# A change to a kernel

A Trainium2 kernel in Tile for eight cores. Each change is traced through the code before it is run; then its result is given, and at the end why.

## The inputs

From the reference program:

~~~python
kernel_name = 'mk_decoder_postln_d1_seqx_r8_ac1edb'
~~~

The reference program's inputs, by name, type and shape, before any split over the cores:

~~~text
x: bfloat16 [32, 128, 128]
ctx_1024: bfloat16 [32, 128, 128]
L0_attn_Wq: bfloat16 [128, 1024]
L0_attn_Wk: bfloat16 [128, 1024]
L0_attn_Wv: bfloat16 [128, 1024]
L0_attn_Wo: bfloat16 [1024, 128]
L0_attn_betas: bfloat16 [1, 16, 1, 64]
L0_xattn_Wq: bfloat16 [128, 128]
L0_xattn_Wk: bfloat16 [128, 128]
L0_xattn_Wv: bfloat16 [128, 128]
L0_ffn_Wg: bfloat16 [128, 8]
L0_ffn_bg: bfloat16 [8]
L0_ffn_W1: bfloat16 [8, 128, 512]
L0_ffn_b1: bfloat16 [8, 512]
L0_ffn_W2: bfloat16 [8, 512, 128]
L0_ffn_b2: bfloat16 [8, 128]
~~~

## The kernel

This version passes the check below.

~~~python
import numpy as np
import concourse.bass as bass
from concourse import mybir
F32 = mybir.dt.float32
BF = mybir.dt.bfloat16
FH = mybir.dt.float16
ALU = mybir.AluOpType
ACTF = mybir.ActivationFunctionType
AX = mybir.AxisListType
PSB = {"ps0": 3, "ps1": 4}
FILL = 0
def input_shard_spec():
    return {
        "x": (("core_a", "core_b", "hbm"), None, None),
        "ctx_1024": (("core_a", "core_b", "hbm"), None, None),
    }
def _tables():
    pos = np.arange(128.0)
    sv = (np.arange(0, 128, 2) + 0.4 * 128) / (1.4 * 128)
    sc = sv[None, :] ** (pos / 512.0)[:, None]
    fr = 1.0 / 10000.0 ** (np.arange(64) / 64.0)
    si, co = np.sin(pos[:, None] * fr), np.cos(pos[:, None] * fr)
    dup = lambda t: np.repeat(t, 2, axis=-1).T
    d = pos[None, :] - pos[:, None]
    dec = np.where(d >= 0, 0.96875 ** np.maximum(d, 0), 0.0)
    perm = np.concatenate([np.arange(0, 128, 2), np.arange(1, 128, 2)])
    return np.concatenate(
        [np.eye(128), dup(co * sc)[:, perm], dup(si * sc)[:, perm], dup(co / sc), dup(si / sc), dec[:, perm], np.eye(128) - 1.0 / 128], axis=1
    ).astype(np.float32)
def kernel(tc, ins, outs):
    nc = tc.nc
    V, A, G, PE, SP = nc.vector, nc.scalar, nc.gpsimd, nc.tensor, nc.sync
    out = outs[0]
    x, ctx = ins["x"], ins["ctx_1024"]
    tabs = nc.inline_tensor(_tables())
    vscr = nc.dram_tensor("vscr", [4, 128, 1024], FH)
    pools = [tc.sbuf_pool(name="const", bufs=1), tc.sbuf_pool(name="work", bufs=2), tc.psum_pool(name="ps", bufs=4)]
    with pools[0] as cp, pools[1] as wp, pools[2] as pp:
        def ct(shape, dt, name):
            return cp.tile(shape, dt, name=name, tag=name)
        cur = [0]
        lastpe = [None]
        def wt(shape, dt, name, bufs=1):
            name = "%s_%d" % (name, cur[0])
            return wp.tile(shape, dt, name=name, tag=name, bufs=bufs)
        def mm(*a, **k):
            lastpe[0] = PE.matmul(*a, **k)
            return lastpe[0]
        def ps(shape, dt=F32, which=None):
            t = "ps%d" % (cur[0] if which is None else which)
            return pp.tile(shape, dt, name=t, tag=t, bufs=PSB[t])
        bank = pp.tile([128, 512], F32, name="bank", tag="bank", bufs=1)
        x_sb = ct([128, 4, 128], BF, "x_sb")
        SP.dma_start(out=x_sb[:], in_=x.rearrange("b t d -> t b d"))
        wk = ct([128, 1024], BF, "wk")
        A.dma_start(out=wk[:], in_=ins["L0_attn_Wk"][:, :])
        wq = ct([128, 1024], BF, "wq")
        SP.dma_start(out=wq[:], in_=ins["L0_attn_Wq"][:, :])
        wv = ct([128, 1024], BF, "wv")
        A.dma_start(out=wv[:], in_=ins["L0_attn_Wv"][:, :])
        betr = ct([128, 8, 64], BF, "betr")
        betT = ct([128, 16], BF, "betT")
        bview = ins["L0_attn_betas"][:, :, :, :].rearrange("a (h f) b v -> f (a b h) v", f=2)
        for f in range(2):
            SP.dma_start(out=betr[64 * f:64 * f + 64], in_=bview[f].unsqueeze(0).to_broadcast([64, 8, 64]))
        for c in range(2):
            SP.dma_start(out=betT[64 * c:64 * c + 64, :], in_=ins["L0_attn_betas"][:, :, :, :].rearrange("a h b v -> v (a b h)"))
        idb = ct([128, 128], BF, "idb")
        G.memset(idb[:], 1.0)
        G.affine_select(out=idb[:], in_=idb[:], pattern=[[-1, 128]], compare_op=ALU.is_equal, fill=0.0, base=0, channel_multiplier=1)
        sel = ct([128, 2], FH, "sel")
        G.memset(sel[:], 0.0)
        G.memset(sel[0:64, 0:1], 1.0)
        G.memset(sel[64:128, 1:2], 1.0)
        mhalf = ct([128, 2], F32, "mhalf")
        G.memset(mhalf[:], -0.5)
        io8 = ct([128, 8], F32, "io8")
        G.iota(io8[:], pattern=[[-1, 8]], base=8, channel_multiplier=0, allow_small_or_imprecise_dtypes=True)
        b2p = ct([128, 128], BF, "b2p")
        G.memset(b2p[:], 0.0)
        mk = [ct([128, 2, 128], BF, "mk%d" % e) for e in range(2)]
        for e in range(2):
            G.memset(mk[e][:], 0.0)
            G.memset(mk[e][:, :, 8:9], 1.0)
        x2h = [ct([128, 2, 128], BF, "x2h%d" % e) for e in range(2)]
        for e in range(2):
            G.memset(x2h[e][:, :, 0:1], 1.0)
        wz = ct([128, 256], BF, "wz")
        V.memset(wz[:], 0.0)
        def fill(n):
            for k in range(n):
                mm(bank[:, 256:512], lhsT=wz[:, 0:128], rhs=wz[:], start=True, stop=True)
        fill(10)
        warm = ct([128, 1], F32, "warm")
        A.activation(out=warm[:], in_=mhalf[:, 0:1], func=ACTF.Exp)
        xT = ct([128, 4, 128], BF, "xT")
        p = ps([128, 4, 128], BF)
        for b in range(4):
            PE.transpose(p[:, b, :], x_sb[:, b, :], idb[:])
        V.tensor_copy(out=xT[:], in_=p[:])
        V2 = [ct([128, 2, 16, 64], FH, "V2%d" % e) for e in range(2)]
        Vs = [ct([128, 2, 16, 64], FH, "Vs%d" % e) for e in range(2)]
        omg = ct([128, 8, 64], FH, "omg")
        gT = ct([128, 16], F32, "gT")
        L = {}
        def late_loads():
            L["ctx"] = ct([128, 4, 128], BF, "ctx_sb")
            SP.dma_start(out=L["ctx"][:], in_=ctx.rearrange("b t d -> t b d"))
            xw = L["xw"] = ct([128, 3, 128], BF, "xw")
            for i, n in enumerate(["Wq", "Wk", "Wv"]):
                SP.dma_start(out=xw[:, i, :], in_=ins["L0_xattn_" + n][:, :])
            tb = L["tb"] = ct([128, 7, 128], F32, "tb")
            SP.dma_start(out=tb[:], in_=tabs[:, :].rearrange("p (i n) -> p i n", i=7))
            wo = L["wo"] = ct([128, 16, 128], BF, "wo")
            for c in range(2):
                SP.dma_start(out=wo[64 * c:64 * c + 64, :, :], in_=ins["L0_attn_Wo"][:, :].rearrange("(j v) d -> v j d", v=64))
            wg = L["wg"] = ct([128, 8], BF, "wg")
            SP.dma_start(out=wg[:], in_=ins["L0_ffn_Wg"][:, :])
            bgb = L["bgb"] = ct([128, 8], BF, "bgb")
            SP.dma_start(out=bgb[:], in_=ins["L0_ffn_bg"][:].partition_broadcast(128))
            SP.dma_start(out=b2p[0:8, :], in_=ins["L0_ffn_b2"][:, :])
        def late_loads2():
            w1b = L["w1b"] = ct([128, 8, 512], BF, "w1b")
            SP.dma_start(out=w1b[:], in_=ins["L0_ffn_W1"][:, 0, :].unsqueeze(0).to_broadcast([128, 8, 512]))
            w1 = L["w1"] = ct([128, 8, 512], BF, "w1")
            SP.dma_start(out=w1[:], in_=ins["L0_ffn_W1"][:, :, :].rearrange("e d h -> d e h"))
            w2 = L["w2"] = ct([128, 8, 4, 128], BF, "w2")
            for e8 in range(8):
                SP.dma_start(out=w2[:, e8], in_=ins["L0_ffn_W2"][e8].rearrange("(c p) d -> p c d", p=128))
        def wprep():
            for q in range(8):
                G.tensor_tensor(out=L["w1"][:, q], in0=L["w1"][:, q], in1=L["w1b"][:, q], op=ALU.subtract)
            SP.dma_start(out=L["w1"][0:1], in_=ins["L0_ffn_b1"][:, :].unsqueeze(0))
        def gates():
            A.activation(out=gT[:], in_=betT[:], func=ACTF.Tanh, scale=0.5)
            A.activation(out=omg[:], in_=betr[:], func=ACTF.Tanh, scale=0.5)
            V.tensor_scalar(out=gT[:], in0=gT[:], scalar1=0.5, scalar2=0.5, op0=ALU.mult, op1=ALU.add)
            V.tensor_scalar(out=omg[:], in0=omg[:], scalar1=-0.5, scalar2=0.5, op0=ALU.mult, op1=ALU.add)
        def vproj(e):
            for c in range(2):
                b = 2 * c + e
                vsb = wt([128, 1024], FH, "vsb%d" % c)
                for hf in range(2):
                    pvv = ps([128, 512])
                    mm(pvv[:], lhsT=xT[:, b, :], rhs=wv[:, hf * 512:(hf + 1) * 512], start=True, stop=True)
                    A.copy(out=vsb[:, hf * 512:(hf + 1) * 512], in_=pvv[:])
                SP.dma_start(out=vscr[b], in_=vsb[:])
                L["vload"] = SP.dma_start(out=V2[e][:, c], in_=vscr[b].rearrange("t f -> (t f)").rearrange("(u p v) -> p u v", p=128, v=64))
                yield
        def vscale(e):
            for c in range(2):
                for n in range(2):
                    L["vs"] = G.tensor_tensor(out=Vs[e][:, c, n * 8:n * 8 + 8], in0=V2[e][:, c, n * 8:n * 8 + 8], in1=omg[:], op=ALU.mult)
        def xkv():
            xw, tb = L["xw"], L["tb"]
            cT = ct([128, 4, 128], BF, "cT")
            p = ps([128, 4, 128], BF)
            for b in range(4):
                PE.transpose(p[:, b, :], L["ctx"][:, b, :], idb[:])
            A.copy(out=cT[:], in_=p[:])
            yield
            wqr = ct([128, 2, 128], F32, "wqr")
            G.tensor_copy(out=wqr[:, 0, :], in_=xw[:, 0, :])
            wkr = ct([128, 128], BF, "wkr")
            for src, dst in ((xw[:, 0, :], wqr[:, 1, :]), (xw[:, 1, :], wkr[:])):
                s2 = src.rearrange("p (i two) -> p i two", two=2)
                d2 = dst.rearrange("p (i two) -> p i two", two=2)
                G.tensor_scalar(out=d2[:, :, 0], in0=s2[:, :, 1], scalar1=-1.0, scalar2=None, op0=ALU.mult)
                G.tensor_copy(out=d2[:, :, 1], in_=s2[:, :, 0])
            wqf = L["wqf"] = ct([128, 2, 128], F32, "wqf")
            pw = ps([128, 256])
            mm(pw[:], lhsT=tb[:, 6, :], rhs=wqr[:].rearrange("p i d -> p (i d)"), start=True, stop=True)
            A.copy(out=wqf[:].rearrange("p i d -> p (i d)"), in_=pw[:])
            wgf = L["wgf"] = ct([128, 8], F32, "wgf")
            G.tensor_copy(out=wgf[:], in_=L["wg"][:])
            bgf = L["bgf"] = ct([128, 8], F32, "bgf")
            G.tensor_copy(out=bgf[:], in_=L["bgb"][:])
            yield
            khT = L["khT"] = ct([128, 4, 128], F32, "khT")
            cf = cT[:].rearrange("p b t -> p (b t)")
            pks = wt([128, 2, 4, 128], F32, "pks")
            for i, w in enumerate((xw[:, 1, :], wkr[:])):
                pk = ps([128, 512])
                mm(pk[:], lhsT=w, rhs=cf, start=True, stop=True)
                A.copy(out=pks[:, i].rearrange("p b t -> p (b t)"), in_=pk[:])
            yield
            tmpk = wt([128, 4, 128], F32, "tmpk")
            G.tensor_tensor(out=khT[:], in0=pks[:, 0], in1=tb[:, 3, :].unsqueeze(1).to_broadcast([128, 4, 128]), op=ALU.mult)
            G.tensor_tensor(out=tmpk[:], in0=pks[:, 1], in1=tb[:, 4, :].unsqueeze(1).to_broadcast([128, 4, 128]), op=ALU.mult)
            G.tensor_tensor(out=khT[:], in0=khT[:], in1=tmpk[:], op=ALU.add)
            vh = L["vh"] = ct([128, 4, 128], F32, "vh")
            pv = ps([128, 4, 128])
            for b in range(4):
                mm(pv[:, b, :], lhsT=cT[:, b, :], rhs=xw[:, 2, :], start=True, stop=True)
            A.copy(out=vh[:], in_=pv[:])
            yield
        fl = lambda t: t[:].rearrange("p t j -> p (t j)")
        S = [dict(), dict()]
        marks = []
        def unit(t, c, u, f):
            o = u * 128 + f * 64
            return t[64 * c:64 * c + 64, o:o + 64]
        def a_proj(e):
            d = S[e]
            T = d["T"] = {}
            d["sk"] = wt([128, 2048], FH, "sk")
            d["sq"] = wt([128, 2048], FH, "sq")
            E = {}
            for nm, W in (("q", wq), ("k", wk)):
                T[nm] = wt([128, 128, 16], FH, nm + "T")
                for g in range(4):
                    p = ps([128, 4, 128])
                    for jj in range(4):
                        j = g * 4 + jj
                        for c in range(2):
                            mm(p[64 * c:64 * c + 64, jj, :], lhsT=W[:, j * 64:(j + 1) * 64], rhs=xT[:, 2 * c + e, :], start=True, stop=True)
                    o = T[nm][:, :, g * 4:(g + 1) * 4].rearrange("p t j -> p j t")
                    if g != 2:
                        d["lastE"] = A.copy(out=o, in_=p[:])
                    else:
                        d["lastT"] = V.tensor_copy(out=o, in_=p[:])
                    if g % 2:
                        yield
            yield from a_elu(e, "q", d["sq"])
        def a_elu(e, nm, dst):
            d = S[e]
            E = wt([128, 2048], BF, nm + "e")
            t = fl(d["T"][nm])
            for o in range(0, 2048, 1024):
                os_ = slice(o, o + 1024)
                A.activation(out=E[:, os_], in_=t[:, os_], func=ACTF.Exp)
                V.tensor_scalar(out=dst[:, os_], in0=t[:, os_], scalar1=0.0, scalar2=None, op0=ALU.max)
                V.tensor_scalar(out=E[:, os_], in0=E[:, os_], scalar1=1.0, scalar2=None, op0=ALU.min)
                add = G if nm == "k" else V
                add.tensor_tensor(out=dst[:, os_], in0=E[:, os_], in1=dst[:, os_], op=ALU.add)
                if nm == "k":
                    s3 = dst[:, os_].rearrange("p (u s) -> p u s", s=64)
                    G.tensor_tensor(out=s3[:, :, 0:32], in0=s3[:, :, 0:32], in1=s3[:, :, 32:64], op=ALU.add)
                yield
        def a_zc(e):
            d = S[e]
            s3 = d["sk"][:].rearrange("p (u s) -> p u s", s=64)
            t1 = s3
            V.tensor_tensor(out=t1[:, :, 0:16], in0=t1[:, :, 0:16], in1=t1[:, :, 16:32], op=ALU.add)
            zc = wt([128, 2, 16], F32, "zc")
            V.tensor_reduce(out=zc[:].rearrange("p n h -> p (n h)"), in_=t1[:, :, 0:16], op=ALU.add, axis=AX.X)
            V.tensor_tensor(out=zc[:, 1, :], in0=zc[:, 0, :], in1=zc[:, 1, :], op=ALU.add)
            V.reciprocal(out=zc[:], in_=zc[:])
            rz = d["rz"] = wt([128, 16, 2], F32, "rz")
            V.tensor_tensor(out=rz[:].rearrange("p (n h) f -> p n (h f)", n=2), in0=zc[:], in1=gT[:].unsqueeze(1).to_broadcast([128, 2, 16]), op=ALU.mult)
        def a_sqn(e, n):
            d = S[e]
            sq = d["sq"]
            if n == 0:
                d["sqn"] = wt([128, 2048], FH, "sqn")
                d["A0"] = wt([128, 2, 16, 64], FH, "A0")
                d["A1"] = wt([128, 2, 8, 64], FH, "A1")
            sqn = d["sqn"]
            pz = ps([128, 8, 2])
            for h in range(8):
                u = n * 8 + h
                for f in range(2):
                    mm(pz[64 * f:64 * f + 64, h, :], lhsT=sq[:, u * 128 + f * 64:u * 128 + f * 64 + 64], rhs=sel[:], start=True, stop=True)
            rsb = wt([128, 8, 2], BF, "rsqb%d" % n)
            with nc.allow_low_precision(reason="rounded once, as a copy would"):
                V.reciprocal(out=rsb[:], in_=pz[:])
            yield
            for hh in range(2):
                p = ps([128, 4, 128])
                for h in range(4):
                    for c in range(2):
                        mm(p[64 * c:64 * c + 64, h, :], lhsT=rsb[:, hh * 4 + h, c:c + 1].to_broadcast([128, 64]), rhs=idb[:], start=True, stop=True)
                o = n * 1024 + hh * 512
                rb = p[:].rearrange("p h s -> p (h s)")
                if e == 1:
                    rb = wt([128, 512], FH, "rb%d" % hh)[:]
                    A.copy(out=rb, in_=p[:].rearrange("p h s -> p (h s)"))
                V.tensor_tensor(out=sqn[:, o:o + 512], in0=sq[:, o:o + 512], in1=rb, op=ALU.mult)
                yield
        def a_lin(e, n):
            d = S[e]
            sq, sqn = d["sq"], d["sqn"]
            for k in range(n + 1):
                p = [ps([128, 8, 64]) for c in range(2)]
                for h in range(8):
                    for c in range(2):
                        for f in range(2):
                            mm(p[c][64 * f:64 * f + 64, h, :], lhsT=unit(sq, c, (n - k) * 8 + h, f), rhs=unit(sqn, c, n * 8 + h, f), start=True, stop=True)
                for c in range(2):
                    A.copy(out=d["A1"][:, c] if k else d["A0"][:, c, n * 8:n * 8 + 8], in_=p[c][:])
                yield
        def a_exp(e, n):
            d = S[e]
            qf, kf = fl(d["T"]["q"]), fl(d["T"]["k"])
            if n == 0:
                d["P"] = [[wt([128, 8, 64], FH, "P%d%d" % (c, m)) for m in range(2)] for c in range(2)]
            nms = []
            p = [ps([128, 8, 64]) for c in range(2)]
            for h in range(8):
                for c in range(2):
                    for f in range(2):
                        mm(p[c][64 * f:64 * f + 64, h, :], lhsT=unit(qf, c, n * 8 + h, f), rhs=unit(kf, c, n * 8 + h, f), start=True, stop=True)
            for c in range(2):
                nm = wt([128, 8], BF, "nm%d%d" % (c, n))
                V.tensor_reduce(out=nm[:], in_=p[c][:], op=ALU.max, axis=AX.X, negate=True)
                nms.append(nm)
            yield
            p2 = [ps([128, 8, 64]) for c in range(2)]
            for h in range(8):
                for c in range(2):
                    for f in range(2):
                        mm(p2[c][64 * f:64 * f + 64, h, :], lhsT=unit(kf, c, n * 8 + h, f), rhs=unit(qf, c, n * 8 + h, f), start=(h == 0), stop=False, skip_group_check=True)
            for c in range(2):
                for h in range(8):
                    for f in range(2):
                        mm(p2[c][64 * f:64 * f + 64, h, :], lhsT=nms[c][:, h:h + 1].to_broadcast([128, 64]), rhs=idb[:, 64 * f:64 * f + 64], start=False, stop=True, skip_group_check=True)
                d["lastexp"] = A.activation(out=d["P"][c][n][:], in_=p2[c][:], func=ACTF.Exp, scale=0.125)
            yield
        def a_norm(e, n):
            d = S[e]
            pz = ps([128, 8, 2])
            for c in range(2):
                for h in range(8):
                    mm(pz[64 * c:64 * c + 64, h, :], lhsT=d["P"][c][n][:, h, :], rhs=sel[:], start=True, stop=True)
            rzs = wt([128, 8, 2], FH, "rzs%d" % n)
            with nc.allow_low_precision(reason="rounded once, as a copy would"):
                V.reciprocal(out=rzs[:], in_=pz[:])
            yield
            for c in range(2):
                p = ps([128, 8, 64])
                for h in range(8):
                    for f in range(2):
                        mm(p[64 * f:64 * f + 64, h, :], lhsT=rzs[:, h, f:f + 1].to_broadcast([128, 64]), rhs=idb[:, 64 * c:64 * c + 64], start=True, stop=True)
                rb = p[:]
                if e == 1:
                    rb = wt([128, 8, 64], FH, "rp%d" % c)[:]
                    A.copy(out=rb, in_=p[:])
                V.tensor_tensor(out=d["P"][c][n][:], in0=d["P"][c][n][:], in1=rb, op=ALU.mult)
                yield
        def a_out(e, n):
            d = S[e]
            P, A0, A1 = d["P"], d["A0"], d["A1"]
            if n == 0:
                d["soft"] = wt([128, 16, 128], FH, "qe")
                d["lin"] = wt([128, 16, 128], FH, "ke")
            def ov(t, f):
                return t[:].rearrange("p j (n u f l) -> p n f u l j", n=2, f=2, l=4)[:, n, f]
            def sp4(t):
                return t[:].rearrange("p u (l j) -> p u l j", l=4)
            def fs(f):
                return slice(64 * f, 64 * f + 64)
            pn = [ps([128, 8, 64]) for f in range(2)]
            for h in range(8):
                for f in range(2):
                    for c in range(2):
                        mm(pn[f][64 * c:64 * c + 64, h, :], lhsT=Vs[e][fs(f), c, n * 8 + h, :], rhs=P[c][n][fs(f), h, :], start=True, stop=True)
            for f in range(2):
                A.copy(out=ov(d["soft"], f), in_=sp4(pn[f]))
            yield
            pl = [ps([128, 8, 64]) for f in range(2)]
            for h in range(8):
                for k in range(n, -1, -1):
                    for f in range(2):
                        for c in range(2):
                            mm(pl[f][64 * c:64 * c + 64, h, :], lhsT=V2[e][fs(f), c, (n - k) * 8 + h, :], rhs=A1[fs(f), c, h, :] if k else A0[fs(f), c, n * 8 + h, :], start=(k == n), stop=(k == 0))
            for f in range(2):
                V.tensor_tensor(out=ov(d["lin"], f), in0=sp4(pl[f]), in1=d["rz"][:, n * 8:n * 8 + 8, f].unsqueeze(2).unsqueeze(3).to_broadcast([128, 8, 4, 16]), op=ALU.mult)
            yield
        def a_wo(e):
            d = S[e]
            rT = d["rT"] = wt([128, 2, 2, 64], F32, "rT")
            po = [ps([128, 128]) for c in range(2)]
            for i, t in enumerate((d["soft"], d["lin"])):
                for j in range(16):
                    for c in range(2):
                        mm(po[c][:], lhsT=L["wo"][64 * c:64 * c + 64, j, :], rhs=t[64 * c:64 * c + 64, j, :], start=(j == 0 and i == 0), stop=(j == 15 and i == 1))
            for c in range(2):
                V.tensor_tensor(out=rT[:, :, c, :], in0=po[c][:].rearrange("p (q i) -> p i q", i=2), in1=xT[:, 2 * c + e, :].rearrange("p (q i) -> p i q", i=2), op=ALU.add)
            yield
        def stats(src, pfx):
            ag = wt([128, 2, 2], F32, pfx + "ag")
            for c in range(2):
                st = wt([128, 6], F32, pfx + "st%d" % c)
                V.bn_stats(out=st[:], in_=src[:, c, :])
                V.bn_aggr(out=ag[:, c, :], in_=st[:])
            rs = wt([128, 2], F32, pfx + "rs")
            V.tensor_scalar(out=rs[:], in0=ag[:, :, 1], scalar1=1e-5, scalar2=None, op0=ALU.add)
            i = G.tensor_tensor(out=rs[:], in0=rs[:], in1=mhalf[:], op=ALU.pow)
            return ag, rs, i
        def norm(dst, src, ag, rs, c, lo=0):
            V.tensor_scalar(out=dst[:, c, lo:], in0=src[:, c, lo:], scalar1=ag[:, c, 0:1], scalar2=rs[:, c:c + 1], op0=ALU.subtract, op1=ALU.mult)
        def anorm(dst, src, ag, rs, cs, name):
            nb = wt([128, 2], F32, name)
            V.scalar_tensor_tensor(out=nb[:], in0=ag[:, :, 0], scalar=-1.0, in1=rs[:], op0=ALU.mult, op1=ALU.mult)
            for c in cs:
                A.activation(out=dst[:, c, :], in_=src[:, c, :], func=ACTF.Identity, scale=rs[:, c:c + 1], bias=nb[:, c:c + 1])
        def f_xattn(e):
            d = S[e]
            tb, rT = L["tb"], d["rT"]
            idf = tb[:, 0, :]
            def tab(k):
                return tb[:, k, :].rearrange("p (i q) -> p i q", i=2).unsqueeze(2).to_broadcast([128, 2, 2, 64])
            def v4(t):
                return t.rearrange("p (i c q) -> p i c q", i=2, c=2)
            pq = ps([128, 2, 256])
            for i in range(2):
                mm(pq[:, i, :], lhsT=L["wqf"][:, i, :], rhs=rT[:].rearrange("p i c q -> p (i c q)"), start=True, stop=True)
            qh = wt([128, 2, 2, 64], F32, "qh")
            tq = wt([128, 2, 2, 64], F32, "tq")
            V.tensor_tensor(out=qh[:], in0=v4(pq[:, 0, :]), in1=tab(1), op=ALU.mult)
            V.tensor_tensor(out=tq[:], in0=v4(pq[:, 1, :]), in1=tab(2), op=ALU.mult)
            yield
            pc = ps([128, 2, 2, 64])
            for c in range(2):
                for i, q in enumerate((qh, tq)):
                    mm(pc[:, c], lhsT=L["khT"][:, 2 * c + e, :], rhs=q[:, :, c, :], start=(i == 0), stop=(i == 1))
            scT = wt([128, 2, 2, 64], F32, "scT")
            V.tensor_tensor(out=scT[:], in0=pc[:].rearrange("p c i q -> p i c q"), in1=tab(5), op=ALU.mult)
            yield
            pr = ps([128, 2, 128])
            for i in range(2):
                PE.transpose(pr[:, i, :], rT[:, i].rearrange("p c q -> p (c q)"), idf)
            ag, rs, _ = stats(pr, "a")
            x1 = wt([128, 2, 128], F32, "x1")
            for i in range(2):
                norm(x1, pr, ag, rs, i)
            px = ps([128, 2, 128])
            for i in range(2):
                for c in range(2):
                    mm(px[64 * c:64 * c + 64, i, :], lhsT=scT[:, i, c, :], rhs=L["vh"][:, 2 * c + e, :], start=True, stop=True)
            t = wt([128, 2, 128], F32, "res")
            for i in range(2):
                V.scalar_tensor_tensor(out=t[:, i, :], in0=px[:, i, :], scalar=rs[:, i:i + 1], in1=x1[:, i, :], op0=ALU.mult, op1=ALU.add)
            yield
            ag, rs, d["lnpow"] = stats(t, "b")
            x2 = d["x2"] = ct([128, 2, 128], F32, "x2%d" % e)
            for c in range(2):
                norm(x2h[e], t, ag, rs, c, 1)
            p = ps([128, 2, 128], BF)
            for c in range(2):
                PE.transpose(p[:, c, :], x2h[e][:, c, :], idb[:])
            x2b = d["x2b"] = ct([128, 256], BF, "x2b%d" % e)
            V.tensor_copy(out=x2b[:], in_=p[:].rearrange("p c t -> p (c t)"))
            anorm(x2, t, ag, rs, (0, 1), "nb")
            yield
        def f_gate(e):
            d = S[e]
            x2 = d["x2"]
            pt = ps([128, 2, 128])
            for c in range(2):
                PE.transpose(pt[:, c, :], x2[:, c, :], L["tb"][:, 0, :])
            x2f = wt([128, 2, 128], F32, "x2f")
            A.copy(out=x2f[:], in_=pt[:])
            yield
            pg = ps([128, 2, 8])
            for c in range(2):
                mm(pg[:, c, :], lhsT=x2f[:, c, :], rhs=L["wgf"][:], start=True, stop=True)
            lg = d["lg"] = wt([128, 2, 8], F32, "lg")
            V.tensor_tensor(out=lg[:], in0=pg[:], in1=L["bgf"][:].unsqueeze(1).to_broadcast([128, 2, 8]), op=ALU.add)
            lm = wt([128, 2], F32, "lm")
            V.tensor_reduce(out=lm[:], in_=lg[:], op=ALU.max, axis=AX.X)
            V.tensor_tensor(out=lg[:], in0=lg[:], in1=lm[:].unsqueeze(2).to_broadcast([128, 2, 8]), op=ALU.subtract)
            eq = wt([128, 2, 8], F32, "eq")
            V.scalar_tensor_tensor(out=eq[:], in0=lg[:], scalar=0.0, in1=io8[:].unsqueeze(1).to_broadcast([128, 2, 8]), op0=ALU.is_ge, op1=ALU.mult)
            em = wt([128, 2], F32, "em")
            V.tensor_reduce(out=em[:], in_=eq[:], op=ALU.max, axis=AX.X)
            mf = d["mf"] = ct([128, 2, 8], F32, "mf%d" % e)
            V.tensor_tensor(out=mf[:], in0=eq[:], in1=em[:].unsqueeze(2).to_broadcast([128, 2, 8]), op=ALU.is_equal)
            yield
            V.tensor_copy(out=mk[e][:, :, 0:8], in_=mf[:])
            pm = ps([128, 2, 128])
            for c in range(2):
                mm(pm[:, c, :], lhsT=mk[e][:, c, :], rhs=idb[:], start=True, stop=True)
            M9 = ct([128, 256], BF, "M9%d" % e)
            A.copy(out=M9[:], in_=pm[:].rearrange("p c t -> p (c t)"))
            yield
            pb = ps([128, 2, 128])
            for c in range(2):
                mm(pb[:, c, :], lhsT=M9[:, c * 128:(c + 1) * 128], rhs=b2p[:], start=True, stop=True)
            acc = d["acc"] = ct([128, 2, 128], F32, "acc%d" % e)
            f_gw(e)
            for c in range(2):
                V.scalar_tensor_tensor(out=acc[:, c, :], in0=pb[:, c, :], scalar=d["wgt"][:, c:c + 1], in1=x2[:, c, :], op0=ALU.mult, op1=ALU.add)
            V.tensor_tensor(out=mf[:], in0=mf[:], in1=d["wgt"][:].unsqueeze(2).to_broadcast([128, 2, 8]), op=ALU.mult)
            yield
        def f_gw(e):
            d = S[e]
            t = wt([128, 2, 8], F32, "gt")
            A.activation(out=t[:], in_=d["lg"][:], func=ACTF.Tanh, scale=0.5)
            den = wt([128, 2, 8], F32, "gden")
            V.tensor_scalar(out=den[:], in0=t[:], scalar1=-1.0, scalar2=1.0, op0=ALU.mult, op1=ALU.add)
            V.reciprocal(out=den[:], in_=den[:])
            V.scalar_tensor_tensor(out=t[:], in0=t[:], scalar=1.0, in1=den[:], op0=ALU.add, op1=ALU.mult)
            wgt = d["wgt"] = ct([128, 2], F32, "wgt%d" % e)
            V.tensor_reduce(out=wgt[:], in_=t[:], op=ALU.add, axis=AX.X)
            V.reciprocal(out=wgt[:], in_=wgt[:])
        def f_ffn(e, experts):
            d = S[e]
            k = 0
            for e8 in experts:
                hs = wt([128, 4, 256], BF, "hs", bufs=2)
                w = e if e == 0 else e8 % 2
                for i in range(2):
                    ph = ps([128, 2, 256], which=w)
                    for ch in range(2):
                        mm(ph[:, ch, :], lhsT=L["w1"][:, e8, (2 * i + ch) * 128:(2 * i + ch + 1) * 128], rhs=d["x2b"][:], start=True, stop=True)
                    A.activation(out=hs[:, 2 * i:2 * i + 2, :], in_=ph[:], func=ACTF.Silu)
                yield
                py = ps([128, 2, 128], which=w)
                for ch in range(4):
                    for c in range(2):
                        mm(py[:, c, :], lhsT=hs[:, ch, c * 128:(c + 1) * 128], rhs=L["w2"][:, e8, ch, :], start=(ch == 0 and c == 0), stop=(ch == 3), skip_group_check=True)
                for c in range(2):
                    V.scalar_tensor_tensor(out=d["acc"][:, c, :], in0=py[:, c, :], scalar=d["mf"][:, c, e8:e8 + 1], in1=d["acc"][:, c, :], op0=ALU.mult, op1=ALU.add)
            yield
        def f_half(i):
            d = S[1]
            for e8 in range(8):
                hs = wt([128, 4, 128], BF, "hh", bufs=3)
                ph = ps([128, 4, 128], which=e8 % 2)
                for ch in range(4):
                    mm(ph[:, ch, :], lhsT=L["w1"][:, e8, ch * 128:(ch + 1) * 128], rhs=d["x2b"][:, i * 128:(i + 1) * 128], start=True, stop=True)
                A.activation(out=hs[:], in_=ph[:], func=ACTF.Silu)
                py = ps([128, 128], which=e8 % 2)
                for ch in range(4):
                    mm(py[:], lhsT=hs[:, ch, :], rhs=L["w2"][:, e8, ch, :], start=(ch == 0), stop=(ch == 3))
                V.scalar_tensor_tensor(out=d["acc"][:, i, :], in0=py[:], scalar=d["mf"][:, i, e8:e8 + 1], in1=d["acc"][:, i, :], op0=ALU.mult, op1=ALU.add)
                yield
            t = d["acc"][:, i, :]
            st, ag, rs = (ct([128, k], F32, "%s%d" % (n, i)) for n, k in (("hst", 6), ("hag", 2), ("hrs", 1)))
            V.bn_stats(out=st[:], in_=t)
            V.bn_aggr(out=ag[:], in_=st[:])
            V.tensor_scalar(out=rs[:], in0=ag[:, 1:2], scalar1=1e-5, scalar2=None, op0=ALU.add)
            G.tensor_tensor(out=rs[:], in0=rs[:], in1=mhalf[:, 0:1], op=ALU.pow)
            mine = ct([128, 128], BF, "half%d" % i)
            V.tensor_scalar(out=mine[:], in0=t, scalar1=ag[:, 0:1], scalar2=rs[:], op0=ALU.subtract, op1=ALU.mult)
            every = ct([128, 8, 128], BF, "ehalf%d" % i)
            with tc.collective(replica_groups=[list(range(8))], shared_outs=[every[:]], sems=1) as cc:
                (recv,) = cc.sems
                cc.remote_dma_broadcast_einops(every[:], mine[:], remote_sem=recv, repeat="R p f -> S p R f")
                cc.wait_inc(recv, 16, acquire=[every[:]])
            ov = out.rearrange("(r c e) (q i) d -> e i c q r d", c=2, e=2, i=2)[1, i]
            for c in range(2):
                SP.dma_start(out=ov[c], in_=every[64 * c:64 * c + 64])
            yield
        def f_end(e):
            d = S[e]
            t = d["acc"]
            mine = ct([128, 2, 128], BF, "mine%d" % e)
            ag, rs, _ = stats(t, "c")
            anorm(mine, t, ag, rs, (1,), "nc")
            norm(mine, t, ag, rs, 0)
            every = ct([128, 8, 256], BF, "every%d" % e)
            with tc.collective(replica_groups=[list(range(8))], shared_outs=[every[:]], sems=1) as cc:
                (recv,) = cc.sems
                cc.remote_dma_broadcast_einops(every[:], mine[:].rearrange("p c d -> p (c d)"), remote_sem=recv, repeat="R p f -> S p R f")
                cc.wait_inc(recv, 16, acquire=[every[:]])
            ov = out.rearrange("(r c e) (q i) d -> e c q r (i d)", c=2, e=2, i=2)[e]
            for c in range(2):
                SP.dma_start(out=ov[c], in_=every[64 * c:64 * c + 64])
            yield
        def chain(*gs):
            for g in gs:
                if g is not None:
                    yield from g
        def once(fn, *a):
            fn(*a)
            yield
        def zip_(*gs):
            gs = list(gs)
            while gs:
                for g in list(gs):
                    cur[0] = g[0]
                    try:
                        next(g[1])
                    except StopIteration:
                        gs.remove(g)
        def run(e, *gs):
            zip_(*[(e, g) for g in gs])
        run(0, a_proj(0))
        run(1, vproj(0))
        late_loads()
        late_loads2()
        gates()
        run(1, xkv())
        run(0, chain(a_exp(0, 0), a_exp(0, 1)), a_sqn(0, 0))
        zip_((0, chain(a_norm(0, 0), a_norm(0, 1))), (0, chain(a_sqn(0, 1), a_lin(0, 0), a_lin(0, 1))), (1, a_proj(1)))
        run(0, chain(a_elu(0, "k", S[0]["sk"]), once(a_zc, 0)), once(vscale, 0))
        vs0 = L["vs"]
        zip_((0, chain(a_out(0, 0), a_out(0, 1), a_wo(0))), (1, vproj(1)))
        run(0, chain(f_xattn(0), f_gate(0)))
        run(1, chain(a_exp(1, 0), a_exp(1, 1), a_norm(1, 0), a_norm(1, 1)), chain(a_sqn(1, 0), a_sqn(1, 1), a_lin(1, 0), a_lin(1, 1)))
        run(1, chain(a_elu(1, "k", S[1]["sk"]), once(a_zc, 1)))
        run(1, once(vscale, 1))
        run(1, once(wprep))
        run(1, chain(a_out(1, 0), a_out(1, 1), a_wo(1)))
        run(1, f_xattn(1))
        run(0, f_ffn(0, range(8)))
        run(0, f_end(0))
        run(1, f_gate(1))
        run(1, f_half(0))
        run(1, f_half(1))
        for k in range(FILL):
            mm(bank[:, 256:384], lhsT=wz[:, 0:128], rhs=wz[:, 0:128], start=True, stop=True)
~~~

## The check

Each version is built for the chip and then run in the instruction-level simulator with its race detector on. The run must end, and the outputs must be finite and agree with the reference within bounds. A version can fail by a data race, a semaphore race, a deadlock, NaN or inf, wrong values, a read of memory that it has not written, or a refusal by the build. The simulator fills memory that was never written with NaN and refuses most reads of bytes that still belong to an earlier tile. Tile gives a tile its slot at its first write; tiles of one tag take their slots in the order in which the code first writes them, while other ready work may be reordered; a deadlock over slots is found when the kernel is built.

## Change 1, to the kernel above

~~~diff
--- before.py
+++ after.py
@@ -7,8 +7,8 @@
 ALU = mybir.AluOpType
 ACTF = mybir.ActivationFunctionType
 AX = mybir.AxisListType
-PSB = {"ps0": 3, "ps1": 4}
-FILL = 0
+PSB = {"ps0": 4, "ps1": 3}
+FILL = 129
 def input_shard_spec():
     return {
         "x": (("core_a", "core_b", "hbm"), None, None),
@@ -27,8 +27,72 @@
     return np.concatenate(
         [np.eye(128), dup(co * sc)[:, perm], dup(si * sc)[:, perm], dup(co / sc), dup(si / sc), dec[:, perm], np.eye(128) - 1.0 / 128], axis=1
     ).astype(np.float32)
+ORDER = {
+    "PE": [
+        (2202, 2203), (26, 40), (2204, 2212), (42, 85), (122, 122), (87, 112), (124, 128), (184, 215), (2213, 2216), (218, 233), (2217, 2218),
+        (235, 266), (284, 308), (267, 282), (130, 168), (310, 341), (172, 174), (344, 351), (179, 182), (353, 384), (419, 434), (402, 417),
+        (385, 400), (436, 451), (471, 486), (453, 469), (488, 495), (515, 539), (559, 574), (497, 513), (541, 548), (576, 607), (550, 557),
+        (628, 643), (610, 617), (645, 698), (619, 626), (791, 793), (2219, 2222), (831, 831), (700, 715), (833, 833), (716, 731), (1068, 1117),
+        (2223, 2228), (757, 788), (2229, 2233), (1119, 1150), (797, 828), (1168, 1183), (837, 868), (1151, 1166), (1185, 1192), (2234, 2235),
+        (871, 1000), (1195, 1236), (1003, 1004), (1239, 1320), (1007, 1013), (1322, 1346), (1022, 1025), (1349, 1392), (2236, 2239), (1395, 1495),
+        (2240, 2250), (1498, 1529), (2251, 2251), (1532, 1547), (1036, 1037), (1578, 1609), (2252, 2252), (1042, 1043), (2253, 2258), (1612, 1643),
+        (1045, 1046), (2259, 2266), (1646, 1677), (2267, 2276), (1680, 1743), (1054, 1058), (1851, 1855), (1746, 1809), (1857, 1871), (1812, 1813),
+        (1873, 1887), (1816, 1819), (1889, 1903), (1821, 1834), (1905, 1919), (2277, 2291), (1921, 1951), (2292, 2298), (1845, 1846), (1994, 1995),
+        (2299, 2303), (1953, 1960), (1997, 1998), (1963, 1967), (2304, 2318), (1969, 1976), (2006, 2007), (2020, 2023), (2009, 2010), (2030, 2033),
+        (2025, 2028), (2040, 2043), (2319, 2320), (2035, 2038), (2050, 2053), (2045, 2048), (2060, 2063), (2321, 2322), (2055, 2058), (2070, 2073),
+        (2065, 2068), (2080, 2083), (2075, 2078), (2090, 2093), (2323, 2326), (2085, 2088), (2111, 2114), (2095, 2098), (2121, 2124), (2116, 2119),
+        (2131, 2134), (2126, 2129), (2141, 2144), (2327, 2330), (2136, 2139), (2151, 2154), (2146, 2149), (2161, 2164), (2156, 2159), (2171, 2174),
+        (2166, 2169), (2181, 2184), (2176, 2179), (2186, 2189),
+    ],
+    "Activation": [
+        (36, 95), (114, 114), (113, 113), (118, 118), (129, 129), (123, 123), (747, 747), (125, 125), (283, 283), (131, 131), (162, 169), (300, 300),
+        (173, 175), (155, 155), (738, 738), (418, 418), (401, 401), (154, 154), (183, 183), (470, 470), (461, 461), (514, 549), (608, 608),
+        (558, 558), (679, 679), (609, 627), (794, 794), (792, 792), (832, 834), (678, 678), (677, 677), (733, 733), (732, 732), (789, 790),
+        (1555, 1555), (870, 870), (869, 869), (734, 734), (1193, 1193), (1184, 1184), (1167, 1167), (1550, 1550), (1237, 1365), (1393, 1393),
+        (1375, 1375), (1428, 1428), (1427, 1427), (1479, 1496), (1478, 1478), (1530, 1531), (1040, 1041), (1548, 1548), (1611, 1611), (1044, 1044),
+        (1610, 1610), (1679, 1679), (1059, 1059), (1678, 1678), (1056, 1056), (1853, 1936), (1849, 1850), (1952, 1952), (1949, 1949), (1996, 1996),
+        (1965, 1968), (2011, 2011), (2008, 2008), (2024, 2074), (1986, 1986), (2084, 2185),
+    ],
+    "DVE": [
+        (25, 68), (115, 115), (104, 104), (119, 119), (116, 117), (216, 234), (120, 120), (748, 748), (121, 121), (309, 309), (749, 749), (739, 739),
+        (343, 343), (342, 342), (352, 352), (157, 157), (435, 435), (740, 740), (452, 487), (156, 156), (496, 496), (531, 575), (505, 505),
+        (680, 680), (644, 644), (618, 618), (735, 735), (681, 681), (699, 699), (1551, 1551), (752, 752), (682, 682), (753, 753), (1556, 1556),
+        (754, 754), (1101, 1101), (755, 755), (1118, 1118), (756, 756), (1100, 1100), (830, 830), (829, 829), (1557, 1557), (935, 936), (1194, 1194),
+        (736, 737), (1002, 1002), (1001, 1001), (1228, 1228), (1552, 1552), (1227, 1227), (1238, 1238), (1005, 1006), (1321, 1321), (1011, 1014),
+        (1338, 1338), (1015, 1018), (1348, 1366), (1020, 1020), (1394, 1394), (1376, 1376), (1445, 1445), (1026, 1026), (1021, 1021), (1028, 1028),
+        (1027, 1027), (1029, 1032), (1497, 1497), (1034, 1034), (1039, 1039), (1035, 1035), (1560, 1560), (1038, 1038), (1561, 1561), (1549, 1549),
+        (1562, 1564), (1047, 1047), (1645, 1645), (1048, 1048), (1644, 1644), (1049, 1052), (1060, 1060), (1053, 1053), (1061, 1064), (1745, 1745),
+        (1067, 1067), (1744, 1744), (1065, 1066), (1811, 1811), (1810, 1810), (1865, 1866), (1814, 1815), (1881, 1882), (1820, 1820), (1897, 1898),
+        (1823, 1823), (1825, 1825), (1824, 1824), (1826, 1827), (1913, 1914), (1829, 1829), (1835, 1835), (1830, 1830), (1837, 1837), (1836, 1836),
+        (1838, 1839), (1929, 1929), (1840, 1840), (1930, 1930), (1841, 1841), (1848, 1848), (1844, 1844), (1945, 1945), (1843, 1843), (1946, 1946),
+        (1847, 1847), (1961, 1961), (1999, 1999), (1962, 1962), (2000, 2004), (2012, 2012), (2005, 2005), (2013, 2015), (1977, 1977), (2016, 2016),
+        (1978, 1978), (2019, 2019), (1981, 1981), (2017, 2017), (1982, 1982), (2018, 2018), (2029, 2029), (1979, 1979), (2039, 2039), (1980, 1980),
+        (1983, 1983), (2049, 2049), (1987, 1987), (2059, 2059), (1985, 1985), (2069, 2101), (2120, 2120), (2102, 2102), (2130, 2130), (2104, 2104),
+        (2140, 2195),
+    ],
+    "Pool": [
+        (18, 18), (16, 17), (13, 13), (21, 21), (15, 15), (24, 24), (14, 14), (22, 23), (19, 19), (11, 11), (20, 20), (12, 12), (164, 165),
+        (167, 167), (163, 163), (166, 166), (170, 171), (750, 750), (176, 176), (751, 751), (744, 744), (741, 741), (745, 746), (742, 743),
+        (1574, 1574), (177, 177), (1572, 1572), (178, 178), (1573, 1573), (1558, 1558), (1571, 1571), (1559, 1565), (1575, 1575), (1567, 1567),
+        (1566, 1566), (1576, 1576), (1019, 1019), (1553, 1553), (1569, 1569), (1033, 1033), (1554, 1554), (1570, 1570), (1568, 1568), (1828, 2194),
+    ],
+    "SP": [
+        (3, 10), (134, 143), (126, 126), (132, 132), (127, 127), (133, 133), (144, 795), (835, 835), (796, 796), (836, 1577),
+    ],
+}
+OTHER = ("DMACopy", "TilePoolBoundary", "RemoteDMABroadcastHostgenTriggerAnt", "RegisterAlu", "ISA")
+def _issue_order(tc, first):
+    traced = list(tc.nc.cur_bb.bb.instructions)[first:]
+    info = mybir.DependencyInfo(mybir.DependencyClass.NoSync, mybir.DependencyReason.DATA)
+    for name, runs in ORDER.items():
+        own = [(k, i) for k, i in enumerate(traced) if str(i.engine).split(".")[-1] == name and (str(i.opcode).split(".")[-1] not in OTHER or (name == "SP" and "DMACopy" in str(i.opcode)))]
+        seq = [i for a, b in runs for k, i in own if a <= k <= b]
+        assert name == "SP" or len(seq) == len(own) == len({i.name for i in seq})
+        for a, b in zip(seq, seq[1:]):
+            tc.add_manual_dep(b, a.name, info, reason="issue order")
 def kernel(tc, ins, outs):
     nc = tc.nc
+    first = len(nc.cur_bb.bb.instructions)
     V, A, G, PE, SP = nc.vector, nc.scalar, nc.gpsimd, nc.tensor, nc.sync
     out = outs[0]
     x, ctx = ins["x"], ins["ctx_1024"]
@@ -602,3 +666,4 @@
         run(1, f_half(1))
         for k in range(FILL):
             mm(bank[:, 256:384], lhsT=wz[:, 0:128], rhs=wz[:, 0:128], start=True, stop=True)
+        _issue_order(tc, first)
~~~

### Trace

1. The hunks in order.
 - `PSB = {"ps0": 4, "ps1": 3}` swaps the slot counts of two PSUM tags.
 - `FILL = 129` adds 129 trailing matmuls into `bank[:, 256:384]`.
 - `ORDER`, `OTHER` and `_issue_order` add NoSync edges between neighbours of a listed order on five engines.
 - `first = len(...)` records where tracing begins.
 - The final call applies the edges. No tile, operand shape, flag or DMA changes.

2. PSUM space. `ps0` takes 4 banks, `ps1` 3, `bank` 1, which makes 8. The Trainium skill's PSUM page gives 8 banks of 2 KiB per partition. Each `ps` tile is at most 512 fp32 wide. It fits exactly.

3. Do the indices match the trace? Three pool boundaries take 0-2 and the first eight DMAs 3-10. Pool instructions take 11-24: `idb` 11-12, `sel` 13-15, `mhalf` 16, iota 17, `b2p` 18, `mk` 19-22, `x2h` 23-24. The `wz` memset is 25, `fill(10)` 26-35, `warm` 36, the transposes 37-40 and the `xT` copy 41. The PE list begins its projections at `(42, 85)`. `vproj` is 122-133, `late_loads` 134-143, `late_loads2` 144-153, `gates` 154-157 and `xkv` 158-183. These agree with the engine lists, for instance `(179, 182)` on PE and `(183, 183)` on Activation. The last fills are 2202-2330, which is 129 indices, and the PE list reaches 2330. The length assertion has no visible mismatch.

4. Does the Pool list reverse a dependent pair? It runs 18, 16-17, 13, 21, 15, 24, 14, 22-23, 19, 11, 20, 12. `sel` is zeroed by 13 before 15 and 14, which write disjoint halves. 21 precedes 22, 19 precedes 20, and 11 precedes 12. Every overlapping pair keeps its traced order.

5. `ps0`, first disturbed place. `a_exp(0, 0)` writes p with 184-215, `a_sqn` pz with 218-233, and p2 with 235-266. The bias matmuls are 267-282 for c=0 and 284-299 for c=1; the first broadcast tile is 301-308. PE issues `(284, 308), (267, 282)`. Could the reversal break accumulation? The two p2 tiles are separate banks, and both had their start matmuls in 235-266, so neither clears the other's bits. Slots: p takes two, pz one, p2[0] the fourth, and p2[1] and tile 301 reuse p's two after 216 and 217. Activation then runs 283 and later 300, both after their matmuls. This closes.

6. `ps1` with only three slots, at its tightest. `a_exp(1, 0)` takes two tiles at 1068-1099 and `a_sqn` one at 1102-1117. p2 at 1119-1150 needs two of them back. DVE runs 1101, 755, 1118, 756, 1100; all read matmuls issued earlier on PE, while 755 and 756 belong to `a_zc(0)`, whose Pool inputs 741, 742, 750 and 751 stand before. So p2 gets its slots, and tile 1185 gets the third after the remaining release. Activation runs 1193, 1184, 1167, after PE has issued 1168-1183, 1151-1166 and 1185-1192. No wait returns to a later PE instruction.

7. A later `ps1` stretch, `a_out(1, ...)`: tiles at 1578 (two), 1612 (two), 1646 (two), 1680 (two). The readers are 1611, 1610 on Activation, 1645, 1644 on DVE, then 1679, 1678. DVE puts 1047 before 1645; 1047 needs PE 1045-1046, which PE issues before `(1646, 1677)`. Activation puts 1059 between 1679 and 1678; it needs `lg`, finished by DVE 1049 or so, which itself does not need 1680. Three slots suffice and no loop forms.

8. The expert tail. `f_half(0)` starts at 2020 with ten instructions per expert. `which=e8 % 2` gives ps0 to 2020, 2025, 2040, 2045 and ps1 to 2030, 2035, 2050. PE issues 2020, 2009, 2030, 2025, 2040, 2035, so each tag's first writes still ascend. The second half begins at 2111 on ps0 after 2085, while 2095 is ps1. The `hh` tiles ascend in `(2084, 2185)`, with three slots.

9. Early slices elsewhere. Activation issues 747 (second half of `a_elu(0, "k")`) before 125, and DVE 748 before 739: disjoint columns of `ke` and `sk`, with all k evacuations (86, 95, 104, 113) ahead. Activation issues 794 before 792: disjoint halves of `vsb0`. Pool runs `wprep` pieces before some `vscale`, on other tiles. SP issues 126, 132, 127, 133, with each store ahead of its reload. All close.

10. The fills. PE begins `(2202, 2203), (26, 40)`, so two fills traced last are to issue before `fill(10)`, which writes the overlapping columns 256:512 of `bank`. Do they contradict a write-after-write edge and form a cycle? All are on TensorE, all use `start=True`, and nothing reads `bank`. Between two TensorE instructions on a bank Tile gives queue order only, with no semaphore. Whether that order is a hard edge from traced position is not shown in the printed lines. This is the one place where a build-time cycle remains conceivable. The values are harmless either way, and the `wz` operand comes from DVE's first entry, 25.

11. Could the fills corrupt an open accumulation group? The Trainium skill's PSUM page confines a start matmul's clearing to its own bank and quadrants; `bank` holds no other tile. It closes.

12. Weighing. Slots, dependent pairs and accumulation groups hold under the listed order. The riskiest access is fill 2202 ahead of 26 in `bank`, closed in data by same-engine issue into columns nobody reads, with some doubt over a scheduler edge. The forecast is that the version passes; failing that, a deadlock found at build.

Verdict before the run: it passes the check (chance of passing: 70 in 100).

### Result

The version deadlocked.

~~~text
concourse.bass_interp.DeadlockException: Deadlock detected!
Core 0, ins I-144, InstMatmult from kernel.py::111 deadlocked waiting for instruction I-2684, InstMatmult from kernel.py::111 to start in instruction I-144
Core 0, ins I-145, InstMatmult from kernel.py::111 deadlocked waiting for instruction I-144, InstMatmult from kernel.py::111 to start in instruction I-145
Core 0, ins I-153, InstMatmult from kernel.py::111 deadlocked waiting for instruction I-152, InstMatmult from kernels/tile_own_
~~~

## Trying a fix

Step 10 names the place. I-144, likely 26 at the head of `fill(10)`, waits for I-2684, likely 2203, whose write to `bank` columns 256:384 is ordered behind 26-35. The message is cut after I-153. The listed pair must follow `(26, 40)`; every other fill already does.

~~~diff
--- before.py
+++ after.py
@@ -30,5 +30,5 @@
 ORDER = {
     "PE": [
-        (2202, 2203), (26, 40), (2204, 2212), (42, 85), (122, 122), (87, 112), (124, 128), (184, 215), (2213, 2216), (218, 233), (2217, 2218),
+        (26, 40), (2202, 2212), (42, 85), (122, 122), (87, 112), (124, 128), (184, 215), (2213, 2216), (218, 233), (2217, 2218),
         (235, 266), (284, 308), (267, 282), (130, 168), (310, 341), (172, 174), (344, 351), (179, 182), (353, 384), (419, 434), (402, 417),
         (385, 400), (436, 451), (471, 486), (453, 469), (488, 495), (515, 539), (559, 574), (497, 513), (541, 548), (576, 607), (550, 557),
~~~

All writes of `bank` are then listed in their traced order, so the added edges agree with the order over the overlapping columns. The listed set keeps its 129 trailing fills and its length, and PSUM stays at 8 banks. No operand changes. What remains is a second reversed edge or slot loop elsewhere in the long lists, which the first message could hide; the stretches recounted show none. Chance of passing: 77 in 100.

The patched version passed the check.

The passing run confirms that moving 2202 and 2203 behind `(26, 40)` removes the deadlock; the patched version was not run on a chip. The patch cures the fault: the added edges on `bank` now follow traced order, and `FILL` stays at 129. It gives up only the placing of two fills ahead of the opening ten and of the transposes 37 to 40. The pair had to follow only 26 to 35; the transposes do not write `bank`, so following all of `(26, 40)` was more than the fault required. The printed PE list shows no other fill ahead of 26 to 35.

## Why change 1 failed

An added edge must not run against an order that tracing already recorded. A later-traced write of the same bytes follows the earlier one, even when both are on TensorE and nobody reads the data. The rule comes from the message together with the code. Before the change no edge was added by hand, so the writes to `bank` had only their traced order.

On a chip. The build stops while the instructions are being ordered, so no program exists and nothing reaches a chip.

The trace in hindsight. Step 10 quoted the right entry, `(2202, 2203), (26, 40)`, and asked the right question, then left it open: "Whether that order is a hard edge from traced position is not shown". It argued from harmless values and, with step 12, from columns that nobody reads. Neither matters to an ordering graph. "Queue order only" still means an order, and here the added edge points the opposite way. Step 12 then called the pair "closed in data by same-engine issue", and its sentence that dependent pairs "hold under the listed order" is false for this pair.

The printed code shows the clash: the two column ranges overlap in one tile, and `add_manual_dep` is applied to every pair of neighbours in the list. Step 4 had applied this test to Pool, where it found that "Every overlapping pair keeps its traced order"; the same test on PE fails at the first entry. The slot counts and reversals closed in steps 5 to 9 remain in the patched version.

To carry over. When a change adds an explicit issue order, check that the added edges close no cycle with the recorded ones. On each engine, no two accesses to overlapping bytes of one tile, at least one of them a write, may be listed against their traced order, even when nobody reads the result; filler matmuls that share a scratch bank count too. Cycles that pass through other engines or through slot waits must be ruled out as well.
